# A change to a kernel

A Trainium2 kernel in Tile for eight cores. Each change is traced through the code before it is run; then its result is given, and at the end why.

## The inputs

From the reference program:

~~~python
kernel_name = 'mk_flamingo_gated_d1_seqx_r4_5f5b74'
~~~

The reference program's inputs, by name, type and shape, before any split over the cores:

~~~text
x: bfloat16 [4, 512, 512]
ctx_2048: bfloat16 [4, 1024, 512]
g_xattn: bfloat16 [1]
g_ffn: bfloat16 [1]
L0_xattn_Wq: bfloat16 [512, 512]
L0_xattn_bq: bfloat16 [512]
L0_xattn_Wkv: bfloat16 [512, 1024]
L0_xattn_bkv: bfloat16 [1024]
L0_xattn_Wp: bfloat16 [512, 512]
L0_xattn_bp: bfloat16 [512]
L0_ffn_w1: bfloat16 [2048, 512]
L0_ffn_b1: bfloat16 [2048]
L0_ffn_ln_g: bfloat16 [2048]
L0_ffn_ln_b: bfloat16 [2048]
L0_ffn_w2: bfloat16 [512, 2048]
L0_ffn_b2: bfloat16 [512]
~~~

## The kernel

This version passes the check below.

~~~python
import math
from concourse import mybir
from concourse.kernels.custom_comms.mesh import tile_mesh_allgather_device, tile_mesh_alltoall_device
from concourse.masks import make_identity
AF = mybir.ActivationFunctionType
OP = mybir.AluOpType
AX = mybir.AxisListType
F32 = mybir.dt.float32
BF = mybir.dt.bfloat16
F16 = mybir.dt.float16
RG = [list(range(8))]
MAGIC = 12582912.0
LN255 = math.log(255.0)
SCALE = 1.0 / math.sqrt(32.0)
def input_shard_spec():
    return {
        "x": (("core_a", "core_b"), "hbm", None),
        "ctx_2048": (("core_a", "core_b"), "hbm", None),
        "L0_ffn_w1": (("core_a", "core_b", "hbm"), None),
        "L0_ffn_w2": (None, ("core_a", "core_b", "hbm")),
    }
def kernel(tc, ins, outs):
    nc = tc.nc
    V, S, G, PE = nc.vector, nc.scalar, nc.gpsimd, nc.tensor
    nc_sync = nc.sync
    from contextlib import ExitStack
    with ExitStack() as top:
        per = top.enter_context(tc.sbuf_pool(name="per", bufs=1))
        ctx = per.tile([128, 4, 512], BF, name="ctx")
        nc.sync.dma_start(out=ctx[:], in_=ins["ctx_2048"][0].rearrange("(t p) d -> p t d", p=128))
        wkv = per.tile([128, 4, 1024], BF, name="wkv")
        wkv_d = ins["L0_xattn_Wkv"][:, :].rearrange("(c p) n -> p c n", p=128)
        nc.scalar.dma_start(out=wkv[:, :, 0:512], in_=wkv_d[:, :, 0:512])
        x = per.tile([128, 2, 512], BF, name="x")
        nc.sync.dma_start(out=x[:], in_=ins["x"][0].rearrange("(t p) d -> p t d", p=128))
        wq = per.tile([128, 4, 512], BF, name="wq")
        nc.scalar.dma_start(out=wq[:], in_=ins["L0_xattn_Wq"][:, :].rearrange("(c p) n -> p c n", p=128))
        bkv = per.tile([1, 1024], BF, name="bkv")
        nc.sync.dma_start(out=bkv[:], in_=ins["L0_xattn_bkv"][:].partition_broadcast(1))
        bq = per.tile([1, 512], BF, name="bq")
        nc.sync.dma_start(out=bq[:], in_=ins["L0_xattn_bq"][:].partition_broadcast(1))
        nc.sync.dma_start(out=wkv[:, :, 512:1024], in_=wkv_d[:, :, 512:1024])
        w1 = per.tile([128, 2, 512], BF, name="w1")
        nc.sync.dma_start(out=w1[:], in_=ins["L0_ffn_w1"][:, :].rearrange("(t p) d -> p t d", p=128))
        w2 = per.tile([128, 4, 256], BF, name="w2")
        nc.sync.dma_start(out=w2[:], in_=ins["L0_ffn_w2"][:, :].rearrange("(t p) d -> p t d", p=128))
        gx = per.tile([128, 2], BF, name="gx")
        nc.sync.dma_start(out=gx[:, 0:1], in_=ins["g_xattn"][:].partition_broadcast(128))
        nc.sync.dma_start(out=gx[:, 1:2], in_=ins["g_ffn"][:].partition_broadcast(128))
        wp = per.tile([64, 8, 512], BF, name="wp")
        nc.sync.dma_start(out=wp[:], in_=ins["L0_xattn_Wp"][:, :].rearrange("(r p) n -> p r n", p=64))
        bpB = per.tile([128, 512], BF, name="bpB")
        nc.sync.dma_start(out=bpB[:], in_=ins["L0_xattn_bp"][:].partition_broadcast(128))
        b2B = per.tile([128, 512], BF, name="b2B")
        nc.sync.dma_start(out=b2B[:], in_=ins["L0_ffn_b2"][:].partition_broadcast(128))
        b1 = per.tile([1, 2048], BF, name="b1")
        nc.sync.dma_start(out=b1[:], in_=ins["L0_ffn_b1"][:].partition_broadcast(1))
        lgB = per.tile([128, 2048], BF, name="lgB")
        nc.sync.dma_start(out=lgB[:], in_=ins["L0_ffn_ln_g"][:].partition_broadcast(128))
        lbB = per.tile([128, 2048], BF, name="lbB")
        nc.sync.dma_start(out=lbB[:], in_=ins["L0_ffn_ln_b"][:].partition_broadcast(128))
        idb = per.tile([128, 128], BF, name="idb")
        make_identity(nc, idb[:])
        idh = per.tile([128, 128], F16, name="idh")
        V.tensor_copy(out=idh[:], in_=idb[:])
        idf = per.tile([64, 64], F32, name="idf")
        V.tensor_copy(out=idf[:], in_=idb[0:64, 0:64])
        ones_row = per.tile([1, 128], BF, name="ones_row")
        V.memset(ones_row[:], 1.0)
        ones_f = per.tile([128, 128], F32, name="ones_f")
        V.memset(ones_f[:], 1.0)
        ones_h = per.tile([128, 32], F16, name="ones_h")
        V.memset(ones_h[:], 1.0)
        mhalf = per.tile([128, 1], F32, name="mhalf")
        V.memset(mhalf[:], -0.5)
        mt = per.tile([128, 2, 128], F16, name="mt")
        G.memset(mt[:], 0.0)
        kT = [per.tile([128, 8, 256], F16, name="kT%d" % g) for g in range(2)]
        qT = per.tile([128, 8, 256], F16, name="qT")
        vi = per.tile([128, 32, 64], F16, name="vi")
        sv = per.tile([64, 1], F32, name="sv")
        svc = per.tile([64, 1], F32, name="svc")
        wall = per.tile([128, 8, 2048], BF, name="wall")
        sww = per.tile([128, 2], F32, name="sww")
        b1s = per.tile([1, 2048], F16, name="b1s")
        xb = per.tile([128, 2, 512], F32, name="xb")
        tg = per.tile([128, 2], F32, name="tg")
        def bn_mean_var(pool, src, tag):
            st = pool.tile([128, 6], F32, name="st_" + tag)
            V.bn_stats(out=st[:], in_=src)
            mv = pool.tile([128, 2], F32, name="mv_" + tag)
            V.bn_aggr(out=mv[:], in_=st[:])
            return mv
        def rsqrt_eps(pool, src, tag):
            a = pool.tile([128, 1], F32, name="ve_" + tag)
            G.tensor_scalar(out=a[:], in0=src, scalar1=1.0, scalar2=1e-5, op0=OP.mult, op1=OP.add)
            r = pool.tile([128, 1], F32, name="rs_" + tag)
            G.tensor_tensor(out=r[:], in0=a[:], in1=mhalf[:], op=OP.pow)
            return r
        ae = top.enter_context(tc.sbuf_pool(name="ae", bufs=5))
        amp = top.enter_context(tc.sbuf_pool(name="amp", bufs=3))
        psa = top.enter_context(tc.psum_pool(name="psa", bufs=2))
        psb = top.enter_context(tc.psum_pool(name="psb", bufs=3))
        psv = top.enter_context(tc.psum_pool(name="psv", bufs=1))
        with tc.sbuf_pool(name="pro", bufs=1) as pro, tc.sbuf_pool(name="pro2", bufs=2) as pro2:
            def quant_tile(ps, scale, dst):
                am = pro2.tile([128, 16], F32, name="am")
                V.tensor_reduce(out=am[:], in_=ps.rearrange("p (h d) -> p h d", d=32), axis=AX.X, op=OP.max, apply_absolute_value=True)
                s = pro2.tile([128, 16], F32, name="qs")
                V.tensor_scalar(out=s[:], in0=am[:], scalar1=scale / 127.0, scalar2=1e-8, op0=OP.mult, op1=OP.max)
                rs = pro2.tile([128, 16], F32, name="rs")
                V.reciprocal(out=rs[:], in_=s[:])
                if scale != 1.0:
                    V.tensor_scalar(out=rs[:], in0=rs[:], scalar1=scale, scalar2=None, op0=OP.mult)
                t = pro2.tile([128, 8, 64], F32, name="qt")
                t = t[:].rearrange("p a (b d) -> p (a b) d", d=32)
                V.tensor_tensor(out=t, in0=ps.rearrange("p (h d) -> p h d", d=32), in1=rs[:].unsqueeze(2).to_broadcast([128, 16, 32]), op=OP.mult)
                t2 = pro2.tile([128, 16, 32], F32, name="qt2")
                G.tensor_scalar(out=t2[:], in0=t, scalar1=1.0, scalar2=MAGIC, op0=OP.mult, op1=OP.add)
                V.scalar_tensor_tensor(out=dst, in0=t2[:], scalar=-MAGIC, in1=s[:].unsqueeze(2).to_broadcast([128, 16, 32]), op0=OP.add, op1=OP.mult)
            cT = pro.tile([128, 4, 512], BF, name="cT")
            for c in range(4):
                tp = psa.tile([128, 512], BF, name="tp", tag="pa")
                for t in range(4):
                    PE.transpose(out=tp[:, t * 128:(t + 1) * 128], in_=ctx[:, t, c * 128:(c + 1) * 128], identity=idb[:])
                (S.copy if c % 2 else V.tensor_copy)(out=cT[:, c, :], in_=tp[:])
            xnT = pro.tile([128, 4, 256], F16, name="xnT")
            xn = pro.tile([128, 2, 512], F16, name="xn")
            for t in range(2):
                mv = bn_mean_var(pro2, x[:, t, :], "x")
                r = rsqrt_eps(pro2, mv[:, 1:2], "x")
                V.tensor_scalar(out=xn[:, t, :], in0=x[:, t, :], scalar1=mv[:, 0:1], scalar2=r[:], op0=OP.subtract, op1=OP.mult)
            for c in range(4):
                tp = psa.tile([128, 256], F16, name="tp", tag="pa")
                for t in range(2):
                    PE.transpose(out=tp[:, t * 128:(t + 1) * 128], in_=xn[:, t, c * 128:(c + 1) * 128], identity=idh[:])
                S.copy(out=xnT[:, c, :], in_=tp[:])
            qq = pro.tile([128, 2, 16, 64], F16, name="qq")
            G.memset(qq[:], 0.0)
            qsend = pro.tile([128, 8, 256], F16, name="qsend")
            for t in range(2):
                ps = psb.tile([128, 512], F32, name="proj", tag="pb")
                for c in range(4):
                    PE.matmul(ps[:], lhsT=xnT[:, c, t * 128:(t + 1) * 128], rhs=wq[:, c, :], start=(c == 0), stop=False)
                PE.matmul(ps[:], lhsT=ones_row[:], rhs=bq[:], start=False, stop=True)
                quant_tile(ps[:], SCALE, qq[:, t, :, 0:32])
                tp = psa.tile([128, 8, 128], F16, name="tp", tag="pa")
                for r in range(8):
                    PE.transpose(out=tp[:, r, :], in_=qq[:, t, 2 * r:2 * r + 2, :].rearrange("p a b -> p (a b)"), identity=idh[:])
                S.copy(out=qsend[:, :, t * 128:(t + 1) * 128], in_=tp[:])
            tile_mesh_alltoall_device(tc, qT[:], qsend[:], replica_groups=RG)
            kq = pro.tile([128, 4, 16, 64], F16, name="kq")
            G.memset(kq[:], 0.0)
            G.memset(kq[:, :, :, 32:34], 1.0)
            ksend = [pro.tile([128, 8, 256], F16, name="ksend%d" % g) for g in range(2)]
            for t in range(4):
                ps = psb.tile([128, 512], F32, name="proj", tag="pb")
                for c in range(4):
                    PE.matmul(ps[:], lhsT=cT[:, c, t * 128:(t + 1) * 128], rhs=wkv[:, c, 0:512], start=(c == 0), stop=False)
                PE.matmul(ps[:], lhsT=ones_row[:], rhs=bkv[:, 0:512], start=False, stop=True)
                quant_tile(ps[:], 1.0, kq[:, t, :, 0:32])
                tp = psa.tile([128, 8, 128], F16, name="tp", tag="pa")
                for r in range(8):
                    PE.transpose(out=tp[:, r, :], in_=kq[:, t, 2 * r:2 * r + 2, :].rearrange("p a b -> p (a b)"), identity=idh[:])
                S.copy(out=ksend[t // 2][:, :, (t % 2) * 128:(t % 2 + 1) * 128], in_=tp[:])
                if t % 2:
                    tile_mesh_alltoall_device(tc, kT[t // 2][:], ksend[t // 2][:], replica_groups=RG)
            vsend = pro.tile([128, 8, 4, 64], F16, name="vsend")
            for t in range(4):
                ps = psb.tile([128, 512], F32, name="proj", tag="pb")
                for c in range(4):
                    PE.matmul(ps[:], lhsT=cT[:, c, t * 128:(t + 1) * 128], rhs=wkv[:, c, 512:1024], start=(c == 0), stop=False)
                PE.matmul(ps[:], lhsT=ones_row[:], rhs=bkv[:, 512:1024], start=False, stop=True)
                S.copy(out=vsend[:, :, t, :], in_=ps[:].rearrange("p (r d) -> p r d", d=64))
            vall = pro.tile([128, 32, 64], F16, name="vall")
            tile_mesh_alltoall_device(tc, vall[:].rearrange("p (r t) d -> p r (t d)", t=4), vsend[:].rearrange("p r t d -> p r (t d)"), replica_groups=RG)
            va = pro.tile([128, 64], F32, name="va")
            V.tensor_reduce(out=va[:], in_=vall[:].rearrange("p k d -> p d k"), axis=AX.X, op=OP.max, apply_absolute_value=True)
            tpv = psb.tile([64, 128], F32, name="proj", tag="pb")
            idf128 = pro.tile([128, 128], F32, name="idf128")
            V.tensor_copy(out=idf128[:], in_=idb[:])
            PE.transpose(out=tpv[:], in_=va[:], identity=idf128[:])
            vam = pro.tile([64, 1], F32, name="vam")
            V.tensor_reduce(out=vam[:], in_=tpv[:], axis=AX.X, op=OP.max)
            V.tensor_scalar(out=sv[:], in0=vam[:], scalar1=1.0 / 127.0, scalar2=1e-8, op0=OP.mult, op1=OP.max)
            rsv = pro.tile([64, 1], F32, name="rsv")
            V.reciprocal(out=rsv[:], in_=sv[:])
            dg = pro.tile([64, 64], F32, name="dg")
            V.tensor_scalar(out=dg[:], in0=idf[:], scalar1=rsv[:], scalar2=None, op0=OP.mult)
            rvp = psb.tile([128, 64], F32, name="proj", tag="pb")
            PE.matmul(rvp[:], lhsT=ones_f[0:64, :], rhs=dg[:], start=True, stop=True)
            rvB = pro.tile([128, 64], F32, name="rvB")
            S.copy(out=rvB[:], in_=rvp[:])
            for k in range(4):
                vt = pro2.tile([128, 8, 64], F32, name="qt")
                G.tensor_tensor(out=vt[:], in0=vall[:, 8 * k:8 * k + 8], in1=rvB[:].unsqueeze(1).to_broadcast([128, 8, 64]), op=OP.mult)
                G.tensor_scalar(out=vt[:], in0=vt[:], scalar1=1.0, scalar2=MAGIC, op0=OP.mult, op1=OP.add)
                G.tensor_scalar(out=vi[:, 8 * k:8 * k + 8], in0=vt[:], scalar1=-MAGIC, scalar2=1.0, op0=OP.add, op1=OP.mult)
            svp = psb.tile([64, 1], F32, name="proj", tag="pb")
            for j in range(32):
                PE.matmul(svp[:], lhsT=vi[:, j, :], rhs=ones_h[:, 0:1], start=(j == 0), stop=(j == 31))
            V.tensor_scalar(out=svc[:], in0=svp[:], scalar1=-1024.0, scalar2=sv[:], op0=OP.mult, op1=OP.mult)
            wab = pro.tile([128, 2], F32, name="wab")
            junk = pro.tile([128, 1024], BF, name="junk")
            S.activation(out=junk[:], in_=w1[:].rearrange("p a b -> p (a b)"), func=AF.Abs, accum_out=wab[:, 0:1])
            S.activation(out=junk[:], in_=w2[:].rearrange("p a b -> p (a b)"), func=AF.Abs, accum_out=wab[:, 1:2])
            wabg = pro.tile([128, 8, 2], F32, name="wabg")
            tile_mesh_allgather_device(tc, wabg[:], wab[:], "R p f -> S p R f", replica_groups=RG)
            wabs = pro.tile([128, 2], F32, name="wabs")
            V.tensor_reduce(out=wabs[:], in_=wabg[:].rearrange("p r f -> p f r"), axis=AX.X, op=OP.add)
            wtp = psb.tile([128, 2], F32, name="proj", tag="pb")
            PE.matmul(wtp[:], lhsT=ones_f[:], rhs=wabs[:], start=True, stop=True)
            V.tensor_scalar(out=sww[:], in0=wtp[:], scalar1=1.0 / (2048.0 * 512.0), scalar2=1e-5, op0=OP.mult, op1=OP.max)
            th = pro.tile([128, 4], F32, name="th")
            V.tensor_scalar(out=th[:, 0:2], in0=sww[:], scalar1=0.5, scalar2=None, op0=OP.mult)
            V.tensor_scalar(out=th[:, 2:4], in0=sww[:], scalar1=-0.5, scalar2=None, op0=OP.mult)
            rsw = pro.tile([128, 2], F32, name="rsw")
            V.reciprocal(out=rsw[:], in_=sww[:])
            V.tensor_scalar(out=b1s[:], in0=b1[:], scalar1=rsw[0:1, 0:1], scalar2=None, op0=OP.mult)
            wsend = pro.tile([128, 2048], BF, name="wsend")
            for k, w in enumerate((w1, w2)):
                wf = w[:].rearrange("p a b -> p (a b)")
                neg = pro2.tile([128, 1024], BF, name="neg")
                V.tensor_scalar(out=neg[:], in0=wf, scalar1=th[:, 2 + k:3 + k], scalar2=None, op0=OP.is_lt)
                tq = pro2.tile([128, w.shape[1], w.shape[2]], BF, name="tq%d" % k)
                V.scalar_tensor_tensor(out=tq[:].rearrange("p a b -> p (a b)"), in0=wf, scalar=th[:, k:k + 1], in1=neg[:], op0=OP.is_gt, op1=OP.subtract)
                tp = psa.tile([128, 1024], BF, name="tp", tag="pa")
                if k == 0:
                    for c in range(4):
                        for t in range(2):
                            PE.transpose(out=tp[:, c * 256 + t * 128:c * 256 + (t + 1) * 128], in_=tq[:, t, c * 128:(c + 1) * 128], identity=idb[:])
                else:
                    for u in range(2):
                        for o in range(4):
                            PE.transpose(out=tp[:, u * 512 + o * 128:u * 512 + (o + 1) * 128], in_=tq[:, o, u * 128:(u + 1) * 128], identity=idb[:])
                S.copy(out=wsend[:, k * 1024:(k + 1) * 1024], in_=tp[:])
            tile_mesh_allgather_device(tc, wall[:], wsend[:], "R p f -> S p R f", replica_groups=RG)
            S.activation(out=tg[:], in_=gx[:], func=AF.Tanh)
            for t in range(2):
                V.scalar_tensor_tensor(out=xb[:, t, :], in0=bpB[:], scalar=tg[:, 0:1], in1=x[:, t, :], op0=OP.mult, op1=OP.add)
        osend = per.tile([64, 8, 256], F16, name="osend")
        units = [(0, r, 2) for r in (0, 2, 4, 6)] + [(1, 0, 2), (1, 2, 2)] + [(1, r, 1) for r in (4, 5, 6, 7)]
        def a_step(u, qi, kb, pm):
            half, r0, n = units[u]
            ps = psa.tile([128, 2, 512], F32, name="pa")
            for h in range(2):
                PE.matmul(ps[:, h, :], lhsT=qT[64 * h:64 * h + 64, r0 + qi, half * 128:(half + 1) * 128],
                          rhs=kT[kb // 4][64 * h:64 * h + 64, (kb % 4) * 2:(kb % 4) * 2 + 2, :], start=True, stop=True)
            V.tensor_reduce(out=pm[:, qi, kb, :], in_=ps[:], axis=AX.X, op=OP.max)
        def m_step(u, pm):
            half, r0, n = units[u]
            mx = amp.tile([128, 2, 2], F32, name="mx")
            V.tensor_reduce(out=mx[:, 0:n], in_=pm[:, 0:n].rearrange("p q k h -> p q h k"), axis=AX.X, op=OP.max)
            nm = amp.tile([128, 2, 2], F32, name="nm")
            V.tensor_scalar(out=nm[:, 0:n], in0=mx[:, 0:n], scalar1=-1.0, scalar2=LN255, op0=OP.mult, op1=OP.add)
            hi = mt[:, 0:n].rearrange("p q (h c) -> p q h c", h=2)[:, :, :, 32]
            lo = mt[:, 0:n].rearrange("p q (h c) -> p q h c", h=2)[:, :, :, 33]
            V.tensor_copy(out=hi, in_=nm[:, 0:n])
            V.tensor_tensor(out=lo, in0=nm[:, 0:n], in1=hi, op=OP.subtract)
            tp = psb.tile([128, 2, 128], F16, name="mtp", tag="pb")
            for qi in range(n):
                PE.transpose(out=tp[:, qi, :], in_=mt[:, qi, :], identity=idh[:])
            for h in range(2):
                S.copy(out=qT[64 * h + 32:64 * h + 34, r0:r0 + n, half * 128:(half + 1) * 128], in_=tp[64 * h + 32:64 * h + 34, 0:n, :])
        def b_step(u, b):
            half, r0, n = units[u]
            kt = 4 // n
            e = ae.tile([128, 2, 512], F16, name="e")
            p = ae.tile([128, 2, 512], F16, name="p")
            ps = [psb.tile([128, kt, n * 128], F32, name="pb", tag="pb") for h in range(2)]
            for i in range(kt):
                j = b * kt + i
                g, r, t = j // 16, (j % 16) // 2, j % 2
                for h in range(2):
                    PE.matmul(ps[h][:, i, :], lhsT=kT[g][64 * h:64 * h + 64, r, t * 128:(t + 1) * 128],
                              rhs=qT[64 * h:64 * h + 64, r0:r0 + n, half * 128:(half + 1) * 128], start=True, stop=True)
            for h in range(2):
                S.activation(out=e[:, h, :], in_=ps[h][:].rearrange("p a b -> p (a b)"), func=AF.Exp)
            G.tensor_scalar(out=p[:], in0=e[:], scalar1=1.0, scalar2=1024.0, op0=OP.mult, op1=OP.add)
            return e, p
        def pv_step(u, b, pv, e, p):
            half, r0, n = units[u]
            kt = 4 // n
            w = n * 128
            for i in range(kt):
                j = b * kt + i
                g, r, t = j // 16, (j % 16) // 2, j % 2
                vk = r * 4 + 2 * g + t
                st, sp = (j == 0), (j == 31)
                for h in range(2):
                    PE.matmul(pv[32 * h:32 * h + 32, 0:w], lhsT=vi[:, vk, 32 * h:32 * h + 32], rhs=p[:, h, i * w:(i + 1) * w], start=st, stop=sp)
                for h in range(2):
                    PE.matmul(pv[64 + 32 * h:96 + 32 * h, 0:w], lhsT=ones_h[:], rhs=e[:, h, i * w:(i + 1) * w], start=st, stop=sp)
        def fin(u, pv):
            half, r0, n = units[u]
            w = n * 128
            fb = amp.tile([128, 2, 256], F32, name="fb")
            V.reciprocal(out=fb[64:128, 0, 0:w], in_=pv[64:128, 0:w])
            S.activation(out=fb[64:128, 1, 0:w], in_=pv[0:64, 0:w], func=AF.Identity, bias=svc[:], scale=sv[:])
            V.scalar_tensor_tensor(out=osend[:, r0:r0 + n, half * 128:(half + 1) * 128], in0=fb[64:128, 0, 0:w].rearrange("p (q t) -> p q t", t=128),
                                   scalar=1e-8, in1=fb[64:128, 1, 0:w].rearrange("p (q t) -> p q t", t=128), op0=OP.max, op1=OP.mult)
        TA, TB, TM = 1.14, 0.99, 2.5
        aq = [(u, qi, kb) for u, (_, _, n) in enumerate(units) for qi in range(n) for kb in range(8)]
        bq_ = [(u, b) for u, (_, _, n) in enumerate(units) for b in range(8 * n)]
        pms, pvs, ready, pend = {}, {}, {}, []
        ta = tb = 0.0
        LAG = 3
        def drain(k):
            while len(pend) > k:
                u, b, e, p = pend.pop(0)
                if b == 0:
                    pvs[u] = psv.tile([128, 512], F32, name="pv")
                pv_step(u, b, pvs[u], e, p)
                if b == 8 * units[u][2] - 1:
                    fin(u, pvs.pop(u))
        with tc.manual_schedule(engines={mybir.EngineType.PE}):
            while aq or bq_:
                bt = max(tb, ready.get(bq_[0][0], 1e9)) if bq_ else 1e9
                if aq and ta <= bt:
                    u, qi, kb = aq.pop(0)
                    if u not in pms:
                        pms[u] = amp.tile([128, 2, 8, 2], F32, name="pm")
                    a_step(u, qi, kb, pms[u])
                    ta += TA
                    if qi == units[u][2] - 1 and kb == 7:
                        m_step(u, pms[u])
                        ta += 0.4
                        ready[u] = ta + TM
                else:
                    u, b = bq_.pop(0)
                    tb = bt + TB
                    pend.append((u, b) + b_step(u, b))
                    if len(bq_) % 2 == 0:
                        drain(LAG)
            drain(0)
        with tc.sbuf_pool(name="ff", bufs=1, reuse_waits="tile") as ff, tc.sbuf_pool(name="ff2", bufs=2, reuse_waits="tile") as ff2:
            orecv = ff.tile([64, 8, 256], F16, name="orecv")
            tile_mesh_alltoall_device(tc, orecv[:], osend[:], replica_groups=RG)
            res = ff.tile([128, 2, 512], BF, name="res")
            for t in range(2):
                ps = psb.tile([128, 512], F32, name="po", tag="pb")
                for r in range(8):
                    PE.matmul(ps[:], lhsT=orecv[:, r, t * 128:(t + 1) * 128], rhs=wp[:, r, :], start=(r == 0), stop=(r == 7))
                x1 = ff2.tile([128, 512], F32, name="x1")
                V.scalar_tensor_tensor(out=x1[:], in0=ps[:], scalar=tg[:, 0:1], in1=xb[:, t, :], op0=OP.mult, op1=OP.add)
                mv = bn_mean_var(ff2, x1[:], "f")
                xc = ff2.tile([128, 512], F32, name="xc")
                V.tensor_scalar(out=xc[:], in0=x1[:], scalar1=mv[:, 0:1], scalar2=None, op0=OP.subtract)
                am = ff2.tile([128, 1], F32, name="fam")
                V.tensor_reduce(out=am[:], in_=xc[:], axis=AX.X, op=OP.max, apply_absolute_value=True)
                r1 = rsqrt_eps(ff2, mv[:, 1:2], "f")
                m2 = ff2.tile([128, 1], F32, name="m2")
                V.tensor_scalar(out=m2[:], in0=mv[:, 1:2], scalar1=r1[:], scalar2=r1[:], op0=OP.mult, op1=OP.mult)
                r2 = rsqrt_eps(ff2, m2[:], "f2")
                A = ff2.tile([128, 1], F32, name="A")
                V.tensor_tensor(out=A[:], in0=r1[:], in1=r2[:], op=OP.mult)
                dq = ff2.tile([128, 1], F32, name="dq")
                V.tensor_scalar(out=dq[:], in0=am[:], scalar1=A[:], scalar2=1e-5, op0=OP.mult, op1=OP.max)
                V.tensor_scalar(out=dq[:], in0=dq[:], scalar1=1.0 / 127.0, scalar2=None, op0=OP.mult)
                qs = ff2.tile([128, 1], F32, name="fqs")
                V.reciprocal(out=qs[:], in_=dq[:])
                V.tensor_tensor(out=qs[:], in0=qs[:], in1=A[:], op=OP.mult)
                V.tensor_scalar(out=xc[:], in0=xc[:], scalar1=qs[:], scalar2=MAGIC, op0=OP.mult, op1=OP.add)
                xq = ff2.tile([128, 512], F16, name="xq")
                V.tensor_scalar(out=xq[:], in0=xc[:], scalar1=-MAGIC, scalar2=dq[:], op0=OP.add, op1=OP.mult)
                tp = psb.tile([128, 4, 128], F16, name="tx", tag="pb")
                for c in range(4):
                    PE.transpose(out=tp[:, c, :], in_=xq[:, c * 128:(c + 1) * 128], identity=idh[:])
                xqT = ff2.tile([128, 4, 128], F16, name="xqT")
                V.tensor_copy(out=xqT[:], in_=tp[:])
                s = ff2.tile([128, 2048], F16, name="s")
                for n in range(4):
                    if n % 2 == 0:
                        ph = psa.tile([128, 2, 512], F32, name="ph", tag="pa")
                    for c in range(4):
                        PE.matmul(ph[:, n % 2, :], lhsT=xqT[:, c, :], rhs=wall[:, 2 * n:2 * n + 2, c * 256:(c + 1) * 256], start=(c == 0), stop=False)
                    PE.matmul(ph[:, n % 2, :], lhsT=ones_row[:], rhs=b1s[:, n * 512:(n + 1) * 512], start=False, stop=True)
                    if n % 2:
                        S.activation(out=s[:, (n - 1) * 512:(n + 1) * 512], in_=ph[:].rearrange("p a b -> p (a b)"), func=AF.Silu, scale=sww[:, 0:1])
                g = ff2.tile([128, 2048], F16, name="g")
                acc = ff2.tile([128, 4], F32, name="acc")
                S.activation(out=g[:], in_=s[:], func=AF.Gelu, accum_out=acc[:, 0:1])
                jk = s
                S.activation(out=jk[:], in_=g[:], func=AF.Square, accum_out=acc[:, 1:2])
                mu = ff2.tile([128, 1], F32, name="mu")
                V.tensor_scalar(out=mu[:], in0=acc[:, 0:1], scalar1=1.0 / 2048.0, scalar2=None, op0=OP.mult)
                msq = ff2.tile([128, 1], F32, name="msq")
                V.tensor_tensor(out=msq[:], in0=mu[:], in1=mu[:], op=OP.mult)
                va2 = ff2.tile([128, 1], F32, name="va2")
                V.scalar_tensor_tensor(out=va2[:], in0=acc[:, 1:2], scalar=1.0 / 2048.0, in1=msq[:], op0=OP.mult, op1=OP.subtract)
                V.tensor_scalar(out=va2[:], in0=va2[:], scalar1=0.0, scalar2=None, op0=OP.max)
                r3 = rsqrt_eps(ff2, va2[:], "g")
                y = ff2.tile([128, 2048], F16, name="y")
                V.tensor_scalar(out=y[:], in0=g[:], scalar1=mu[:], scalar2=r3[:], op0=OP.subtract, op1=OP.mult)
                V.tensor_tensor(out=y[:], in0=y[:], in1=lgB[:], op=OP.mult)
                V.tensor_tensor(out=y[:], in0=y[:], in1=lbB[:], op=OP.add)
                S.activation(out=jk[:], in_=y[:], func=AF.Square, accum_out=acc[:, 2:3])
                V.tensor_reduce(out=acc[:, 3:4], in_=y[:], axis=AX.X, op=OP.max, apply_absolute_value=True)
                my = ff2.tile([128, 1], F32, name="my")
                V.tensor_scalar(out=my[:], in0=acc[:, 2:3], scalar1=1.0 / 2048.0, scalar2=None, op0=OP.mult)
                r4 = rsqrt_eps(ff2, my[:], "y")
                dq2 = ff2.tile([128, 1], F32, name="dq2")
                V.tensor_scalar(out=dq2[:], in0=acc[:, 3:4], scalar1=r4[:], scalar2=1e-5, op0=OP.mult, op1=OP.max)
                V.tensor_scalar(out=dq2[:], in0=dq2[:], scalar1=1.0 / 127.0, scalar2=None, op0=OP.mult)
                qs2 = ff2.tile([128, 1], F32, name="qs2")
                V.reciprocal(out=qs2[:], in_=dq2[:])
                V.tensor_tensor(out=qs2[:], in0=qs2[:], in1=r4[:], op=OP.mult)
                V.tensor_scalar(out=y[:], in0=y[:], scalar1=qs2[:], scalar2=1536.0, op0=OP.mult, op1=OP.add)
                V.tensor_scalar(out=y[:], in0=y[:], scalar1=-1536.0, scalar2=None, op0=OP.add)
                ty = psa.tile([128, 16, 128], F16, name="ty", tag="pa")
                for i in range(16):
                    PE.transpose(out=ty[:, i, :], in_=y[:, i * 128:(i + 1) * 128], identity=idh[:])
                yT = ff2.tile([128, 16, 128], F16, name="yT")
                V.tensor_copy(out=yT[:, 0:8], in_=ty[:, 0:8])
                S.copy(out=yT[:, 8:16], in_=ty[:, 8:16])
                po = psb.tile([128, 512], F32, name="po", tag="pb")
                for i in range(16):
                    PE.matmul(po[:], lhsT=yT[:, i, :], rhs=wall[:, i // 2, 1024 + (i % 2) * 512:1024 + (i % 2 + 1) * 512], start=(i == 0), stop=(i == 15))
                V.scalar_tensor_tensor(out=x1[:], in0=b2B[:], scalar=tg[:, 1:2], in1=x1[:], op0=OP.mult, op1=OP.add)
                V.tensor_scalar(out=dq2[:], in0=dq2[:], scalar1=sww[:, 1:2], scalar2=tg[:, 1:2], op0=OP.mult, op1=OP.mult)
                V.scalar_tensor_tensor(out=res[:, t, :], in0=po[:], scalar=dq2[:], in1=x1[:], op0=OP.mult, op1=OP.add)
            rall = ff.tile([128, 8, 2, 512], BF, name="rall")
            tile_mesh_allgather_device(tc, rall[:].rearrange("p r t d -> p r (t d)"), res[:].rearrange("p t d -> p (t d)"), "R p f -> S p R f", replica_groups=RG)
            of = outs[0][:, :, :].flatten_outer_dims().rearrange("(r t p) d -> r p t d", r=8, p=128)
            for r in range(8):
                (nc.sync if r % 2 else nc.scalar).dma_start(out=of[r], in_=rall[:, r])
~~~

## The check

Each version is built for the chip and then run in the instruction-level simulator with its race detector on. The run must end, and the outputs must be finite and agree with the reference within bounds. A version can fail by a data race, a semaphore race, a deadlock, NaN or inf, wrong values, a read of memory that it has not written, or a refusal by the build. The simulator fills memory that was never written with NaN and refuses most reads of bytes that still belong to an earlier tile. Tile gives a tile its slot at its first write; tiles of one tag take their slots in the order in which the code first writes them, while other ready work may be reordered; a deadlock over slots is found when the kernel is built.

## Change 1, to the kernel above

~~~diff
--- before.py
+++ after.py
@@ -239,7 +239,7 @@
             for t in range(2):
                 V.scalar_tensor_tensor(out=xb[:, t, :], in0=bpB[:], scalar=tg[:, 0:1], in1=x[:, t, :], op0=OP.mult, op1=OP.add)
         osend = per.tile([64, 8, 256], F16, name="osend")
-        units = [(0, r, 2) for r in (0, 2, 4, 6)] + [(1, 0, 2), (1, 2, 2)] + [(1, r, 1) for r in (4, 5, 6, 7)]
+        units = [(0, 0, 1), (0, 1, 1)] + [(0, r, 2) for r in (2, 4, 6)] + [(1, 0, 2), (1, 2, 2)] + [(1, r, 1) for r in (4, 5, 6, 7)]
         def a_step(u, qi, kb, pm):
             half, r0, n = units[u]
             ps = psa.tile([128, 2, 512], F32, name="pa")
@@ -247,16 +247,17 @@
                 PE.matmul(ps[:, h, :], lhsT=qT[64 * h:64 * h + 64, r0 + qi, half * 128:(half + 1) * 128],
                           rhs=kT[kb // 4][64 * h:64 * h + 64, (kb % 4) * 2:(kb % 4) * 2 + 2, :], start=True, stop=True)
             V.tensor_reduce(out=pm[:, qi, kb, :], in_=ps[:], axis=AX.X, op=OP.max)
-        def m_step(u, pm):
-            half, r0, n = units[u]
-            mx = amp.tile([128, 2, 2], F32, name="mx")
-            V.tensor_reduce(out=mx[:, 0:n], in_=pm[:, 0:n].rearrange("p q k h -> p q h k"), axis=AX.X, op=OP.max)
+        def m_max(u, pm):
+            half, r0, n = units[u]
             nm = amp.tile([128, 2, 2], F32, name="nm")
-            V.tensor_scalar(out=nm[:, 0:n], in0=mx[:, 0:n], scalar1=-1.0, scalar2=LN255, op0=OP.mult, op1=OP.add)
+            V.tensor_reduce(out=nm[:, 0:n], in_=pm[:, 0:n].rearrange("p q k h -> p q h k"), axis=AX.X, op=OP.max)
+            V.tensor_scalar(out=nm[:, 0:n], in0=nm[:, 0:n], scalar1=-1.0, scalar2=LN255, op0=OP.mult, op1=OP.add)
             hi = mt[:, 0:n].rearrange("p q (h c) -> p q h c", h=2)[:, :, :, 32]
             lo = mt[:, 0:n].rearrange("p q (h c) -> p q h c", h=2)[:, :, :, 33]
             V.tensor_copy(out=hi, in_=nm[:, 0:n])
             V.tensor_tensor(out=lo, in0=nm[:, 0:n], in1=hi, op=OP.subtract)
+        def m_rows(u):
+            half, r0, n = units[u]
             tp = psb.tile([128, 2, 128], F16, name="mtp", tag="pb")
             for qi in range(n):
                 PE.transpose(out=tp[:, qi, :], in_=mt[:, qi, :], identity=idh[:])
@@ -294,17 +295,16 @@
         def fin(u, pv):
             half, r0, n = units[u]
             w = n * 128
-            fb = amp.tile([128, 2, 256], F32, name="fb")
-            V.reciprocal(out=fb[64:128, 0, 0:w], in_=pv[64:128, 0:w])
-            S.activation(out=fb[64:128, 1, 0:w], in_=pv[0:64, 0:w], func=AF.Identity, bias=svc[:], scale=sv[:])
-            V.scalar_tensor_tensor(out=osend[:, r0:r0 + n, half * 128:(half + 1) * 128], in0=fb[64:128, 0, 0:w].rearrange("p (q t) -> p q t", t=128),
-                                   scalar=1e-8, in1=fb[64:128, 1, 0:w].rearrange("p (q t) -> p q t", t=128), op0=OP.max, op1=OP.mult)
-        TA, TB, TM = 1.14, 0.99, 2.5
+            fb = amp.tile([64, 2, 256], F32, name="fb")
+            S.copy(out=fb[:, 0, 0:w], in_=pv[64:128, 0:w])
+            S.activation(out=fb[:, 1, 0:w], in_=pv[0:64, 0:w], func=AF.Identity, bias=svc[:], scale=sv[:])
+            G.tensor_scalar(out=fb[:, 0, 0:w], in0=fb[:, 0, 0:w], scalar1=1.0, scalar2=1e8, op0=OP.mult, op1=OP.min)
+            G.tensor_tensor(out=osend[:, r0:r0 + n, half * 128:(half + 1) * 128], in0=fb[:, 1, 0:w].rearrange("p (q t) -> p q t", t=128),
+                            in1=fb[:, 0, 0:w].rearrange("p (q t) -> p q t", t=128), op=OP.divide)
         aq = [(u, qi, kb) for u, (_, _, n) in enumerate(units) for qi in range(n) for kb in range(8)]
         bq_ = [(u, b) for u, (_, _, n) in enumerate(units) for b in range(8 * n)]
-        pms, pvs, ready, pend = {}, {}, {}, []
-        ta = tb = 0.0
-        LAG = 3
+        pms, pvs, ready, rows, pend = {}, {}, {}, {}, []
+        LAG = 2
         def drain(k):
             while len(pend) > k:
                 u, b, e, p = pend.pop(0)
@@ -314,24 +314,28 @@
                 if b == 8 * units[u][2] - 1:
                     fin(u, pvs.pop(u))
         with tc.manual_schedule(engines={mybir.EngineType.PE}):
+            step, credit = 0, 0.0
             while aq or bq_:
-                bt = max(tb, ready.get(bq_[0][0], 1e9)) if bq_ else 1e9
-                if aq and ta <= bt:
+                if aq:
                     u, qi, kb = aq.pop(0)
                     if u not in pms:
                         pms[u] = amp.tile([128, 2, 8, 2], F32, name="pm")
                     a_step(u, qi, kb, pms[u])
-                    ta += TA
                     if qi == units[u][2] - 1 and kb == 7:
-                        m_step(u, pms[u])
-                        ta += 0.4
-                        ready[u] = ta + TM
-                else:
+                        m_max(u, pms[u])
+                        rows[step + 2] = u
+                        ready[u] = step + 3
+                if step in rows:
+                    m_rows(rows[step])
+                drain(LAG)
+                credit = min(credit + 1.08, 2.0)
+                while bq_ and credit >= 1.0 and ready.get(bq_[0][0], 1e9) <= step:
                     u, b = bq_.pop(0)
-                    tb = bt + TB
                     pend.append((u, b) + b_step(u, b))
-                    if len(bq_) % 2 == 0:
+                    credit -= 1.0
+                    if len(pend) > LAG + 1:
                         drain(LAG)
+                step += 1
             drain(0)
         with tc.sbuf_pool(name="ff", bufs=1, reuse_waits="tile") as ff, tc.sbuf_pool(name="ff2", bufs=2, reuse_waits="tile") as ff2:
             orecv = ff.tile([64, 8, 256], F16, name="orecv")
~~~

### Trace

1. The diff, hunk by hunk.
- `units`: the pair (0,0,2) becomes (0,0,1) and (0,1,1). There are now 11 units, with the same cells of `qT` and `osend`.
- `m_step` is split into `m_max` (VectorE: `pm`, `nm`, `mt`) and `m_rows` (PE transposes in tag `pb`, ScalarE copies into `qT`). Tag `mx` goes, and `nm` is updated in place.
- `fin`: `fb` becomes [64,2,256]. ScalarE now copies the denominators, and GpSimd does the min and the divide.
- `TA, TB, TM`, `ta` and `tb` go, `rows` arrives, and `LAG` becomes 2.
- The interleaving loop is driven by `step` and `credit`.

2. Coverage of the units. Half 0 has r=0, r=1, then pairs 2-3, 4-5, 6-7. Half 1 has pairs 0-1, 2-3, then 4, 5, 6, 7. All 16 cells of `osend` are written once. For n=1, `kt` is 4 and `b` runs over 8, so `j = b * kt + i` goes 0 to 31; `st` and `sp` fire at the ends. The score tile [128,4,128] F32 is 2048 bytes, one bank. For n=2, kt=2 and 16 values of b also give 32 key tiles.

3. Does `m_max` read unwritten bytes? `tensor_reduce` writes `nm[:, 0:n]`, the tensor_scalar rewrites that same range exactly in place, and `hi` and `lo` read 0:n. For n=1 the second half of `nm` and `pm` is untouched and unread. `mt` was memset whole, and `m_rows` transposes only `qi` in range(n).

4. Can a second `m_max` overwrite `mt` before the first `m_rows` reads it? Unit 0 takes steps 0 to 7, so `m_max(0)` is at step 7 and `rows[9] = 0`. Unit 1 ends at step 15, and its `m_max` is emitted six steps after `m_rows(0)`. Unit 2 takes 16 steps and ends at 31. The last units have n=1, again 8 apart. In program order each transpose precedes the next write, and Tile's WAR tracking on `mt` enforces it. The keys of `rows` never coincide.

5. Does scoring start before the rows arrive? `ready[u] = step + 3` while `m_rows` is at step+2: unit 0 has rows at 9 and b_steps from 10. The ScalarE copies into `qT` rows 32:34 and 96:98 are therefore traced before the b_step matmul that reads them, which makes a RAW edge. In the other direction, the a_steps of u that must see zeros in those rows all precede step+2. Other units' a_steps read different r or half.

6. The end of the loop. The a_steps count 16 r-half cells times 8, so 128: steps 0 to 127. `m_max(10)` comes at step 127, `m_rows(10)` at 129, `ready[10]` is 130. Unit 10's eight b entries remain in `bq_`, so `while aq or bq_` still runs at step 129 with `aq` empty. From there credit grows by 1.08 per step and `bq_` empties; the final `drain(0)` takes the remainder. No row update is skipped, and no Python loop runs forever.

7. Slots of `e` and `p`, bufs=5. After `drain(LAG)`, `pend` holds at most 2. Credit is capped at 2.0, so at most two b_steps follow: 3, then 4 entries. At 4, `len(pend) > LAG + 1` drains to 2. At most four `e` and four `p` tiles have pv work outstanding. The tile five back has had its PE matmuls placed earlier in the manual PE order, so no waiting cycle forms here.

8. PSUM slots. `pa` takes 2 x 2 banks, `pb` 3, `pv` 1: eight, as before. Two b_steps in one step need four `pb` tiles, so the fourth waits for the exp of the first; that exp needs only matmuls already ahead on PE and a free `e` slot (step 7). The `mtp` tile is freed by ScalarE copies after its transposes. An `a_step` waits on the VectorE reduce of two steps earlier, itself independent of later PE work.

9. The single `pv` slot. The last pv_step of u is followed at once by `fin(u, pvs.pop(u))`. The next unit's first pv matmul waits for the two ScalarE reads of `pv`. Those reads need PE matmuls already issued and an `fb` slot; `fb` has three, freed by GpSimd operations that need only ScalarE output. GpSimd also makes `p`, but that depends on exps and a free `p` slot (step 7). Program order satisfies every dependence, and no edge points backwards through PE.

10. Operands in `fin`. `S.copy(out=fb[:, 0, 0:w], in_=pv[64:128, 0:w])` reads PSUM partitions 64-127 and writes SBUF partitions 0-63: 64 channels each, starting at quadrant boundaries. ScalarE reads PSUM legally per the Trainium skill's PSUM page. The earlier activation moved 0:64 to 64:128, the same kind of shift in the other direction. `svc` and `sv` are [64,1] at partition 0, matching `pv[0:64]`. Both GpSimd operations touch SBUF only, so the rule that GpSimd has no PSUM access holds.

11. Is the arithmetic the same? Before: max(1/den, 1e-8) times num. Now: num / min(den, 1e8). For positive den these are equal. den sums 4096 values of e of about 255 at most, near 1.04e6, so the clamp is idle; the largest e of a row is near 255, so den is well above zero. In `tensor_tensor`, in0 is slot 1 (numerator) and in1 is slot 0 (denominator), the right way round for `OP.divide`. The rearranged shapes are [64,n,128], as `osend` is. The Trainium skill does not say which ALU operations GpSimd takes in a TENSOR_TENSOR; `G.tensor_tensor(... op=OP.pow)` shows the two-input F32 form in use, but divide itself is a residual risk.

12. GpSimd to GpSimd ordering. The min writes `fb[:, 0]` and the divide reads it, on the same 64 partitions, so each core reads its own partitions. Tile tracks the dependence in any case. `osend` is read by the alltoall after all units, with RAW edges from GpSimd instead of VectorE. Removing `mx` and the VectorE operations takes away no hand-written wait, since every wait is generated by Tile.

13. Weighing. Slot cycles, the shared `mt`, late rows and lost units each close on a printed line. The riskiest new access is the delayed write of `qT` rows 32:34 and 96:98 against the b_step reads; `rows[step + 2] = u` with `ready[u] = step + 3` closes it. What remains is a build refusal of GpSimd divide, which no printed line supports. The forecast is that the version passes.

Verdict before the run: it passes the check (chance of passing: 85 in 100).

### Result

The version was refused by the build.

~~~text
AssertionError: tensor_tensor on nc.gpsimd: divide with in0 dt.float32, in1 dt.float32 and out dt.float16 has no Pool-engine datapath: with a floating-point out the Pool engine runs only pow, or add, subtract and mult on floating-point inputs (neuron-cc: NCC_IBIR766 "the Pool engine only supports pow/add/subtract/mult for float TensorTensor", or NCC_IXCG966 / NCC_IXCG083 when in0 is a 32- or 64-bit integer); use nc.vector.tensor_tensor
~~~

## Trying a fix

The message refuses `divide` on `nc.gpsimd`: with a floating-point output the Pool engine runs only pow, add, subtract and mult. The line is the last one of `fin`, which the change moved to `G.tensor_tensor(out=osend[...]`. Its in0 `fb[:, 1, 0:w]` and in1 `fb[:, 0, 0:w]` are the two float32 operands, and `osend` is the float16 output. Step 11 left this as a residual risk and reasoned from the permitted `OP.pow`. The repair has to put the same division on an engine that takes it. VectorE is the one the message names, and it leaves the copies on ScalarE and the min on GpSimd as the change wants. The other GpSimd `tensor_tensor` calls use `pow` or `mult`, so no other printed line repeats the slip.

~~~diff
--- before.py
+++ after.py
@@ -300,5 +300,5 @@
             S.activation(out=fb[:, 1, 0:w], in_=pv[0:64, 0:w], func=AF.Identity, bias=svc[:], scale=sv[:])
             G.tensor_scalar(out=fb[:, 0, 0:w], in0=fb[:, 0, 0:w], scalar1=1.0, scalar2=1e8, op0=OP.mult, op1=OP.min)
-            G.tensor_tensor(out=osend[:, r0:r0 + n, half * 128:(half + 1) * 128], in0=fb[:, 1, 0:w].rearrange("p (q t) -> p q t", t=128),
+            V.tensor_tensor(out=osend[:, r0:r0 + n, half * 128:(half + 1) * 128], in0=fb[:, 1, 0:w].rearrange("p (q t) -> p q t", t=128),
                             in1=fb[:, 0, 0:w].rearrange("p (q t) -> p q t", t=128), op=OP.divide)
         aq = [(u, qi, kb) for u, (_, _, n) in enumerate(units) for qi in range(n) for kb in range(8)]
~~~

The Pool restriction no longer applies to the division. Both inputs start at partition 0 in SBUF, and Tile draws the wait from the GpSimd min to VectorE. VectorE now waits on work that needs only earlier PE matmuls, so no slot cycle forms. The remaining risk is a second fault that the build stopped short of, in the new PE order or in the later phases; steps 4 to 9 make that unlikely. Chance of passing: 86 in 100.

The patched version stopped with an error in the simulator.

~~~text
concourse.bass_interp.WorkerFailure: Worker process crashed during simulation: 1 (exit code 1), 2 (exit code 1), 3 (exit code 1), 4 (exit code 1), 5 (exit code 1), 6 (exit code 1), 7 (exit code 1), 8 (exit code 1)
Worker 1 raised NotImplementedError: DVE TensorTensor wait:S[Pool_88]>=39 out=[dt.float16@osend_597_set:[[2048, 64], [1, 128]]] in=[dt.float32@fb_976_set+256:[[512, 64], [1, 128]], dt.float32@fb_976_set:[[512, 64], [1, 128]]] op=AluOpType.divide  update:S[DVE_88]++1 layer=timed_kernel: divide has no VectorE implementation on trn2 (neuron-cc rejects it); use GpSimd
(The other workers' errors are in this exception's `raised`, and on stderr.)
~~~

### A second try, on top of the first

The first fault is gone, for the build accepted the kernel, but the first patch fell short: it moved an operation that VectorE does not implement either. Worker 1 stops at a DVE TensorTensor with `divide`; its output is `osend`, 64 partitions by 128 columns, which is a unit with n=1, and its inputs are the two halves of `fb`, 256 elements apart. The message's advice to use GpSimd fails too, since the build refused that for float operands with a float16 output. The division must therefore be split. `V.reciprocal` already runs on float32 in `quant_tile` and in the old `fin`, and GpSimd takes mult on floats. Inverting `fb[:, 0, 0:w]` after the min and multiplying on GpSimd computes num times 1/min(den, 1e8), and keeps the copies, the min and the final product where the change put them.

~~~diff
--- before.py
+++ after.py
@@ -300,6 +300,7 @@
             S.activation(out=fb[:, 1, 0:w], in_=pv[0:64, 0:w], func=AF.Identity, bias=svc[:], scale=sv[:])
             G.tensor_scalar(out=fb[:, 0, 0:w], in0=fb[:, 0, 0:w], scalar1=1.0, scalar2=1e8, op0=OP.mult, op1=OP.min)
-            V.tensor_tensor(out=osend[:, r0:r0 + n, half * 128:(half + 1) * 128], in0=fb[:, 1, 0:w].rearrange("p (q t) -> p q t", t=128),
-                            in1=fb[:, 0, 0:w].rearrange("p (q t) -> p q t", t=128), op=OP.divide)
+            V.reciprocal(out=fb[:, 0, 0:w], in_=fb[:, 0, 0:w])
+            G.tensor_tensor(out=osend[:, r0:r0 + n, half * 128:(half + 1) * 128], in0=fb[:, 1, 0:w].rearrange("p (q t) -> p q t", t=128),
+                            in1=fb[:, 0, 0:w].rearrange("p (q t) -> p q t", t=128), op=OP.mult)
         aq = [(u, qi, kb) for u, (_, _, n) in enumerate(units) for qi in range(n) for kb in range(8)]
         bq_ = [(u, b) for u, (_, _, n) in enumerate(units) for b in range(8 * n)]
~~~

No divide remains. The product has two float32 inputs and a float16 output, a combination the build message allows for mult. The new chain goes GpSimd, VectorE, GpSimd within one `fb` tile, each link ordered by Tile, and needs no later PE work, so three `fb` slots still suffice. The denominators are positive, and the result follows the original reciprocal form. What remains is a fault in the later phases that the simulator had not reached, or the in-place reciprocal. Chance of passing: 89 in 100.

The patched version passed the check.

The run confirms that the reciprocal followed by a GpSimd mult builds, passes the race detector and gives values within the bounds; it was not run on a chip. The patch cures both refusals. It gives up a little of the change: VectorE again does one operation for each unit in `fin`, between two GpSimd operations. The first try's "an engine that takes it" is false of VectorE.

## Why change 1 failed

One rule decides change 1 and a second one the first try, and both come from the messages. With a floating-point output, a Pool `tensor_tensor` runs only pow, or add, subtract and mult on floating-point inputs. VectorE has no `tensor_tensor` divide on trn2 either, so sending the same operation to the other engine only moves the refusal.

Before the change these lines needed no divide: `V.reciprocal` inverted the denominator, and `V.scalar_tensor_tensor` multiplied. The cure returns to that pair of operations, with the product on GpSimd.

On a chip. The build refuses this version, so no program exists and nothing reaches a chip.

The trace in hindsight. Step 11 reached the deciding line and left it open. It checked the operand order of `OP.divide`, then took `G.tensor_tensor(... op=OP.pow)` as support for the two-input F32 form. That line supports pow only. The printed Pool `tensor_tensor` operations of the passing kernel are pow in `rsqrt_eps` and mult in the `vt` loop; divide occurs nowhere in that kernel, on any engine. So the code showed that the operation was new, while the rules themselves come from the messages.

Step 10 tested `fin` for memory and partitions only: having no PSUM operand does not make an ALU operation legal. Step 13 then ranked the `qT` rows as the riskiest access and dismissed the divide because "no printed line supports" a refusal, although no printed line supported acceptance either.

The first try went the same way: it took the message's advice to use VectorE as proof, and the simulator refused divide there. For the quotient, the patched version uses ALU operations that the passing kernel already ran on their engines, reciprocal on VectorE and mult in a Pool `tensor_tensor`, which is the stronger evidence. The `OP.min` in `G.tensor_scalar` is not among them: it occurs nowhere in the passing kernel, and the passing run of the patched version supports it.

The recounted numbers hold: 128 a_steps, `m_rows(10)` at step 129, at most four outstanding `e` tiles, and 4096 keys.

To carry over. When a change moves a two-input floating-point operation to `nc.gpsimd.tensor_tensor`, check the ALU operation itself as well as memory and shapes: by the message, with a floating-point output only pow, add, subtract and mult are accepted. A passing `OP.pow` on the same engine does not vouch for `OP.divide`, and neither does a message that names another engine: VectorE has no such divide on trn2. Write the quotient as `V.reciprocal` and a mult.
